# A change to a kernel

A Trainium2 kernel in raw Bass. Each change is traced through the code before it is run; then its result is given, and at the end why.

## The inputs

The reference program's inputs, by name, type and shape:

~~~text
x: float32 [2, 512, 1024]
ctx_4096: float32 [2, 1024, 1024]
L0_attn_Wq: float32 [1024, 1024]
L0_attn_Wk: float32 [1024, 256]
L0_attn_Wv: float32 [1024, 256]
L0_attn_Wo: float32 [1024, 1024]
L0_xattn_x1_scale: float32 [1]
L0_xattn_x1_zp: float32 [1]
L0_xattn_x2_scale: float32 [1]
L0_xattn_x2_zp: float32 [1]
L0_ffn_weight: float32 [1024, 1024]
L0_ffn_bias: float32 [1024]
~~~

## The kernel

This version passes the check below. Parts that the changes do not touch are left out, as marked.

~~~python
from contextlib import ExitStack
import numpy as np
import concourse.bass as bass
# ... lines 4 to 9 stand in the diff
P = 128
B, T, D = 2, 512, 1024
S2 = 1024
HEADS, KV, DH = 32, 8, 32
HG = HEADS // KV
HALF = DH // 2
KT = D // P
TT = T // P
NT = B * TT
NG = B * KV
VW = 2 * DH + 1
EPS = 1e-5
X_SCALE = 2.0 ** 6
W_SCALE = 2.0 ** 8
QK_SCALE = 2.0 ** 2
V_SCALE = 2.0 ** 4
P_LOG_SCALE = 12 * float(np.log(2.0))
# ... lines 27 to 29 left out
MAGIC = 1.5 * 2.0 ** 23
QMAX = 255.0
Q16MIN, Q16MAX, FRAC = -32768.0, 32767.0, 256.0
SEG = [0, 512, 1024, 896]
# ... lines 34 to 44 stand in the diff
    W_AT = np.cumsum([0] + [4 if p else 1 for p in PERMUTED]).tolist()
    with ExitStack() as es:
        def sb(name, shape, dt):
            return es.enter_context(nc.sbuf_tensor(name, shape, dt))
        def sem(name):
            return es.enter_context(nc.semaphore(name))
        xT = sb("xT", [P, 2, B * KT, T], F16)
# ... lines 52 to 54 left out
        x1 = wqx[:, :].rearrange("p (t n) -> p t n", t=NT)
        wo_reg = sb("wo_reg", [P, 2 * 8 * KT * P], F16)
        wo_sb = wo_reg[:, :].rearrange("p (s n k c) -> p s n k c", s=2, n=8, k=KT)
        ffT = wo_reg[:, :].rearrange("p (s k n) -> p s k n", s=2, k=KT)
# ... lines 59 to 61 left out
        vext = sb("vext", [P, TT, NG, VW], F16)
        rope = sb("rope", [P, 2, T], F32)
        ident = sb("ident", [P, P], F32)
        halves = sb("halves", [P, 4, P], F16)
        ident_h, ident_m, mask_s, mask_st = (halves[:, i, :] for i in range(4))
        ones_h = sb("ones_h", [P, P], F16)
        s1reg = sb("s1reg", [P, 8192], F32)
        stat = sb("stat", [P, NT, 2, 6], F32)
        mv = sb("mv", [P, NT, 2], F32)
        rt = sb("rt", [P, 6, NT], F32)
# ... lines 72 to 75 left out
        qs = sb("qs", [P, 20], F32)
# ... lines 77 to 79 left out
        ra = sb("ra", [P, 2, NT], F32)
# ... lines 81 to 88 left out
        xres = s1reg[:, 7168:8192].rearrange("p (s n) -> p s n", s=2)
        wkvf = wkv[:, :, :, :, :].rearrange("p s n k c -> p (s n k c)").bitcast(F32)
        ogrp = wkvf[:, 0:512].rearrange("p (t c) -> p t c", t=TT)
        osum = wkvf[:, 512:640].rearrange("p (t c) -> p t c", t=TT)
# ... lines 93 to 105 stand in the diff
        q2 = qstack[:, :, :].rearrange("p h t -> p (h t)").rearrange("p (k n) -> p k n", n=D)
        ps = es.enter_context(nc.psum_tensor("ps", [P, 8, 512], F32))
        st_ps = ps[:, 0:3, :].rearrange("p a n -> p (a n)")
        PV, OT, FILL, FLAG = 5, 6, 7, 0
# ... lines 110 to 121 left out
        norm_ready = sem("norm_ready")
# ... lines 123 to 134 left out
        pv_done, pvs_done, den_done = sem("pv_done"), sem("pvs_done"), sem("den_done")
        o_sum, o_norm = sem("o_sum"), sem("o_norm")
        ot_done, ot_hi, ot_lo = sem("ot_done"), sem("ot_hi"), sem("ot_lo")
        xres_in = [sem(f"xres_in{i}") for i in range(2)]
# ... lines 139 to 157 stand in the diff
        block = es.enter_context(nc.Block())
        def attention_c(eng, body):
# ... lines 160 to 171 left out
        def one(i):
            return bass.ds(i, 1)
# ... lines 174 to 177 left out
        def weight_parts(c, hl):
            reg, tile = (wkv, 2 * c) if c < 2 else (wq_sb, 2 * (c - 2)) if c < 6 else (wo_sb, 2 * (c - 6))
            src = wst[:, c % 2, :, :, :]
            if not PERMUTED[c]:
                return [(reg[:, hl, tile:tile + 2, :, :].rearrange("p n k c -> p (n k c)"),
                         src.rearrange("p n k c -> p (n k c)"))]
            return [(reg[:, hl, tile + n, :, 64 * f:64 * f + 64].rearrange("p k (h i) -> p k h i", h=HG),
                     src[:, n, :, :].rearrange("p k (h f i) -> p k h f i", h=HG, f=2)[:, :, :, f, :])
                    for n in range(2) for f in range(2)]
# ... lines 187 to 194 stand in the diff
            return ps[:, at:at + 2, :]
        def ctx_acc(t):
            return two_banks(4 if t < TT or t % 2 else 6)
        def ffn_acc(t):
# ... lines 199 to 216 stand in the diff
            return ap.rearrange("p a n -> p (a n)")
        @block.sync
        def _(sp):
            for t in range(TT):
                sp.dma_start(xin[:, t, :], x_tiles[:, t, :]).then_inc(xin_in[t], 16)
            for c in range(2):
                load_weight(sp, c)
            sp.dma_start(rope[:, :, :], rope_t.rearrange("s p t -> p s t")).then_inc(const_in, 16)
            sp.dma_start(halves[:, :, :], half_t.rearrange("s p t -> p s t")).then_inc(const_in, 16)
            for i, v in enumerate((s1, s2, z1, z2)):
                sp.dma_start(qs[:, i:i + 1], v.rearrange("(a n) -> a n", a=1).broadcast_to([P, 1])).then_inc(par_in, 16)
# ... lines 228 to 261 left out
            for u in range(2):
                sp.dma_start(xres[:, u, :], x_tiles[:, 0, 512 * u:512 * u + 512]).then_inc(xres_in[u], 16)
            def body_d(G, g, tail, ahead, p, u):
                if ahead:
                    maxima(G + 1, (g + 1) * HG)
                if not (isinstance(g, int) and g == 0):
                    sp.wait_ge(wo_added, g)
                    v = 1 - u
# ... lines 270 to 276 stand in the diff
            def ffn_tile(i):
                sp.dma_start(fw_slot(i), ffn_tiles[:, i, :]).then_inc(stage_in[i], 16)
            def residual(c):
# ... lines 280 to 286 stand in the diff
                ffn_tile(i)
            sp.dma_start(bqm, ffn_b.rearrange("(a n) -> a n", a=1).broadcast_to([P, D])).then_inc(bias_in, 16)
            residual(9)
# ... lines 290 to 305 stand in the diff
        def _(act):
            act.dma_start(ident[:, :], ident_t).then_inc(ident_in, 16)
            def rstd(i):
                act.wait_ge(var_ready, i + 1)
                cols = ln_cols(i)
                nc.scalar.activation(rt[:, 1, cols], rt[:, 0, cols], ACT.Sqrt).then_inc(std_ready, 1)
            def xt_high(t):
                for h in range(2):
                    act.wait_ge(xt_done, 2 * t + h + 1)
                    dst = xT[:, 0, KT * (t // TT) + 4 * h:KT * (t // TT) + 4 * h + 4, P * (t % TT):P * (t % TT) + P]
                    nc.scalar.activation(dst, ps[:, 2 * (t % 2) + h, :].rearrange("p (k n) -> p k n", k=4),
                                         ACT.Copy).then_inc(xt_hi, 1)
# ... lines 318 to 325 left out
            def v_high(t):
                act.wait_ge(v_done, t + 1)
                nc.scalar.activation(vext[:, t % TT, KV * (t // TT):KV * (t // TT) + KV, 0:DH],
                                     ps[:, 4 + t % 2, 0:256].rearrange("p (k d) -> p k d", k=KV), ACT.Copy,
                                     scale=V_SCALE / (X_SCALE * W_SCALE)).then_inc(v_hi, 1)
            def normalise(t):
                act.wait_ge(norm_ready, t // 2 + 1)
                nc.scalar.activation(xin[:, t % TT, :], xin[:, t % TT, :], ACT.Identity, scale=rt[:, 4, t:t + 1],
                                     bias=rt[:, 5, t:t + 1]).then_inc(xn_ready, 1)
# ... lines 335 to 385 left out
            def exp(G, j):
# ... lines 387 to 389 left out
                nc.scalar.activation(ebuf[:, j % 2, :], st_ps[:, 0:SCORES], ACT.Exp, scale=EXP_SCALE,
                                     bias=P_LOG_SCALE).then_inc(e_done, 1)
# ... lines 392 to 396 left out
            def pv_out(G, j):
                act.wait_ge(pv_done, G * 4 + (j + 1))
                if not (isinstance(G, int) and G == 0 and j < 2):
                    act.wait_ge(o_norm, G * 4 + (j - 1))
                nc.scalar.activation(pvs[:, j % 2, :, :], ps[:, PV, 0:TT * VW].rearrange("p (t c) -> p t c", t=TT),
                                     ACT.Copy).then_inc(pvs_done, 1)
            def ot_high(G):
                act.wait_ge(ot_done, G + 1)
                nc.scalar.activation(xT[:, 0, one(G), :], ps[:, OT:OT + 1, :], ACT.Copy).then_inc(ot_hi, 1)
            rope_high(10)
            max_row(0, True)
            rope_high(11)
# ... lines 409 to 416 stand in the diff
                    act.wait_ge(rope_mul, G + 12)
                nc.scalar.activation(qtile, ps[:, FILL, :], ACT.Copy).then_inc(q_out, 1)
            def body(G, g, tail, ahead, p=None, u=None):
                context = p is not None and not (isinstance(g, int) and g == 0)
# ... lines 421 to 444 left out
            act.wait_ge(par_ready, 1)
# ... lines 446 to 462 stand in the diff
                if t:
                    act.wait_ge(q1_sum, t)
                nc.scalar.activation(junk, q1[:, t % 2, :], ACT.Copy, accum_out=ra[:, 0, t:t + 1]).then_inc(q1_sum, 1)
            def q1t_copy(t):
                act.wait_ge(q1t_done, t + 1)
                b, tt = t // TT, t % TT
# ... lines 469 to 554 stand in the diff
            def link(ins):
                steps[0] += 1
                ins.then_inc(dve_step, 1)
                dve.wait_ge(dve_step, steps[0])
            def scalars():
                dve.wait_ge(par_in, 64)
                link(nc.vector.reciprocal(qs[:, 4:6], qs[:, 0:2]))
# ... lines 562 to 573 stand in the diff
                    link(nc.vector.bn_stats(stat[:, t, h, :], src[:, 512 * h:512 * h + 512]))
                link(nc.vector.bn_aggr(mv[:, t, :], stat[:, t, :, :]))
            def rstd(i, scale):
                c = ln_cols(i)
                nc.vector.tensor_scalar(rt[:, 0, c], mv[:, c, 1], EPS, None, ALU.add).then_inc(var_ready, 1)
                dve.wait_ge(std_ready, i + 1)
                link(nc.vector.reciprocal(rt[:, 2, c], rt[:, 1, c]))
                link(nc.vector.tensor_tensor(rt[:, 3, c], rt[:, 2, c], rt[:, 2, c], ALU.mult))
                link(nc.vector.tensor_tensor(rt[:, 3, c], rt[:, 3, c], rt[:, 0, c], ALU.mult))
                link(nc.vector.tensor_scalar(rt[:, 3, c], rt[:, 3, c], -0.5, 1.5, ALU.mult, ALU.add))
                link(nc.vector.scalar_tensor_tensor(rt[:, 4, c], rt[:, 2, c], scale, rt[:, 3, c], ALU.mult, ALU.mult))
                last = nc.vector.scalar_tensor_tensor(rt[:, 5, c], mv[:, c, 0], -1.0, rt[:, 4, c], ALU.mult, ALU.mult)
                if LN2 <= i < LN3:
                    link(last)
                    link(nc.vector.tensor_scalar(rt[:, 4, c], rt[:, 4, c], qs[:, 4:5], None, ALU.mult))
                    last = nc.vector.tensor_scalar(rt[:, 5, c], rt[:, 5, c], qs[:, 4:5], qs[:, 2:3], ALU.mult, ALU.add)
                last.then_inc(norm_ready, 1)
            def xt_low(t):
                for h in range(2):
                    dve.wait_ge(xt_hi, 2 * t + h + 1)
                    at = (slice(KT * (t // TT) + 4 * h, KT * (t // TT) + 4 * h + 4), slice(P * (t % TT), P * (t % TT) + P))
# ... lines 595 to 682 left out
            for n in range(4, 11):
# ... lines 684 to 688 left out
                if n + 2 < NCH:
# ... lines 690 to 699 stand in the diff
                    for k in i if ahead else ():
# ... lines 701 to 731 left out
            attention_d(dve, body_d)
# ... lines 733 to 747 stand in the diff
                                        ALU.subtract, ALU.mult).then_inc(cb_out, 1)
            def context_add(t):
                dve.wait_ge(xa_done, t + 1)
                dve.wait_ge(xa_prepared, t + 1)
                nc.vector.scalar_tensor_tensor(x1[:, t, :], flat(ctx_acc(t)), qs[:, 14:15], x1[:, t, :],
                                               ALU.mult, ALU.add).then_inc(xa_added, 1)
            def needs_low(b):
                dve.wait_ge(gram_done, b + 1)
                nc.vector.reduce_max(peak[:, b:b + 1], ps[:, FLAG, 0:P * (b + 1)], AX.X).then_inc(peak_done, 1)
                dve.wait_ge(peak_done, b + 1)
                nc.vector.tensor_scalar(ind[:, b:b + 1], peak[:, b:b + 1], 0.0, None, ALU.is_gt).then_inc(ind_ready, 1)
# ... lines 759 to 800 stand in the diff
                dve.wait_ge(wo_added, 2 * t + 2)
                stats(t, x1[:, t, :])
            def context_and_stats(t):
# ... lines 804 to 812 stand in the diff
            for t in range(TT):
                stats2(t)
# ... lines 815 to 885 stand in the diff
            for t in range(2, NT - 1):
# ... lines 887 to 890 left out
        def _(pool):
            nc.gpsimd.memset(vext[:, :, :, 2 * DH:VW], 1.0).then_inc(setup, 1)
# ... lines 893 to 941 left out
            def link(ins):
                steps[0] += 1
                ins.then_inc(pool_step, 1)
# ... lines 945 to 970 stand in the diff
            def xt(t):
# ... lines 972 to 1038 left out
            def values(G, j):
                low, before = pl_count(G, j)
# ... lines 1041 to 1043 left out
                for qt in range(TT):
                    for k in range(qt + 1):
                        at = SEG[k] + P * (qt - k)
# ... lines 1047 to 1158 left out
            def q1t(t):
                pe.wait_ge(q1_done, t + 1)
                if t:
                    pe.wait_ge(q1t_out, t)
                for k in range(KT):
                    last = nc.tensor.transpose(ps[:, 0, :].bitcast(F16)[:, P * k:P * k + P],
                                               q1[:, t % 2, P * k:P * k + P], ident_h)
                last.then_inc(q1t_done, 1)
# ... lines 1167 to 1178 left out
            def context(t):
                b, at = t // TT, slice(P * (t % TT), P * (t % TT) + P)
                pe.wait_ge(q1t_out, t + 1)
                if t == 0:
                    pe.wait_ge(cb_out, B)
                elif t == TT:
                    pe.wait_ge(wo_added, 2 * NT)
                else:
                    pe.wait_ge(xa_added, t if t < TT else t - 1)
                for k in range(KT):
                    for h in range(2):
# ... lines 1190 to 1227 stand in the diff
                mm(ps[:, FLAG, 256 + b:257 + b], ones_h[:, :], ind[:, b:b + 1], start=True, stop=True).then_inc(ind_sum, 1)
            def product(t, k, xs, ws, halves=range(2), **kw):
                b, at = t // TT, slice(P * (t % TT), P * (t % TT) + P)
                for h in halves:
# ... lines 1232 to 1242 stand in the diff
                    product(t, k, 0, 0, halves, start=(k == 0), stop=False)
            def low_products(t, low, halves=range(2)):
                if t % TT == 0:
                    pe.wait_ge(flag_ready, t // TT + 1)
                    low.append(pe.value_load(flag[0:1, t // TT:t // TT + 1]))
                with pe.If(low[-1] > 0):
                    for k in range(KT):
                        for xs, ws in ((0, 1), (1, 0), (1, 1)):
                            product(t, k, xs, ws, halves, start=False, stop=False)
                product(t, KT - 1, 0, 0, halves, start=False, stop=True).then_inc(acc_done, 1)
            def fixed_point(t, low, halves=range(2)):
                high_products(t, halves)
                low_products(t, low, halves)
            column_sums(0)
            out_transpose(NG - 1)
            for c in range(8, 16):
                pe.wait_ge(wo_added, max(c - 1, 8))
                t = P * (c // 2 - TT)
                if c == 8:
                    output(FILL, 1, slice(t, t + P), 0, range(KT - 1))
                    pe.wait_ge(ot_lo, NG)
                    output(FILL, 1, slice(t, t + P), 0, (KT - 1,)).then_inc(wo_done, 1)
                else:
# ... lines 1266 to 1322 stand in the diff
            low_products(TT, low)
            for t in range(TT + 1, NT - 1):
                fixed_point(t, low)
# ... lines 1326 to 1342 left out
INPUTS = ["x", "ctx_4096", "L0_attn_Wq", "L0_attn_Wk", "L0_attn_Wv", "L0_attn_Wo", "L0_xattn_x1_scale",
          "L0_xattn_x1_zp", "L0_xattn_x2_scale", "L0_xattn_x2_zp", "L0_ffn_weight", "L0_ffn_bias"]
def kernel(**inputs):
    import concourse.bacc as bacc
# ... lines 1347 to 1352 stand in the diff
    aps = [nc.dram_tensor("in_" + n, a.shape, mybir.dt.from_np(a.dtype), kind="ExternalInput").ap() for n, a in arrays.items()]
    out = nc.dram_tensor("out", (B, T, D), F32, kind="ExternalOutput").ap()
    build(nc, *aps, out)
    r = run_bass_kernel_spmd(nc, [{"in_" + n: a for n, a in arrays.items()}], core_ids=[0])
    return r.results[0]["out"]
~~~

## The check

Each version is built for the chip and then run in the instruction-level simulator with its race detector on. The run must end, and the outputs must be finite and agree with the reference within bounds. A version can fail by a data race, a semaphore race, a deadlock, NaN or inf, wrong values, a read of memory that it has not written, or a refusal by the build. The simulator fills memory that was never written with NaN and refuses most reads of bytes that still belong to an earlier tile. The race detector takes semaphore waits and drains, with what follows from them, as order. Queue order serves between TensorE's matmuls and transposes, except in the row-tile case below; on another engine it does not order a compute instruction's write after an earlier compute instruction's read, whatever the distance. It also counts as data races, when nothing orders them, two engines on one PSUM bank and 32-partition quadrant, reads included; two matmuls from different row tiles of one tiling mode into one bank and quadrant; and two Pool instructions in which different Q7 cores both read or both write the same 16 partitions, the cores being counted from each operand's start partition. A wait on an engine's compute instruction covers its earlier compute instructions. Most reads of SBUF or PSUM bytes last written under another tensor's name are refused, padding included.

## Change 1, to the kernel above

~~~diff
--- before.py
+++ after.py
@@ -4,6 +4,8 @@
 import concourse.mybir as mybir
 F32 = mybir.dt.float32
 F16 = mybir.dt.float16
+I16 = mybir.dt.int16
+U8 = mybir.dt.uint8
 ALU = mybir.AluOpType
 ACT = mybir.ActivationFunctionType
 AX = mybir.AxisListType
@@ -34,11 +36,11 @@
 SCORES = 1280
 QK_ROWS = 3 * DH
 ST_ROWS = QK_ROWS + 2
-def build(nc, x, ctx_in, wq, wk, wv, wo, s1, z1, s2, z2, ffn_w, ffn_b, rope_t, ident_t, half_t, out):
+def build(nc, x, ctx_in, wq, wk, wv, wo, s1, z1, s2, z2, ffn_wt, ffn_b, rope_t, ident_t, half_t, out):
     x_tiles = x.rearrange("b (t p) d -> p (b t) d", p=P)
     out_tiles = out.rearrange("b (t p) d -> p (b t) d", p=P)
     ctx_tiles = ctx_in.rearrange("b (k p) n -> p (b k) n", p=P)
-    ffn_tiles = ffn_w.rearrange("(n p) k -> p n k", p=P)
+    ffn_tiles = ffn_wt.rearrange("(k p) n -> p k n", p=P)
     w_src = [wk, wv] + [wq[:, 256 * c:256 * c + 256] for c in range(4)] + [wo[:, 256 * c:256 * c + 256] for c in range(4)]
     NCH = len(w_src)
     PERMUTED = [c == 0 or 2 <= c < 6 for c in range(NCH)]
@@ -93,13 +95,19 @@
         pvs = wkvf[:, 640:640 + 2 * TT * VW].rearrange("p (s t c) -> p s t c", s=2, t=TT)
         ctx_st = s1reg[:, 5120:7168].rearrange("p (s n) -> p s n", s=2)
         stage = s1reg[:, 0:4096].rearrange("p (s n) -> p s n", s=4)
-        xn = s1reg[:, 4096:6144].rearrange("p (s n) -> p s n", s=2)
+        acc16 = s1reg[:, 4096:5120].bitcast(I16).rearrange("p (s n) -> p s n", s=2)
+        out16 = s1reg[:, 5120:6144].bitcast(I16).rearrange("p (s n) -> p s n", s=2)
         tmp = s1reg[:, 6144:8192].rearrange("p (s n) -> p s n", s=2)
         qtile = wkvf[:, 1280:1792]
         ffn_out = [tmp[:, 0, :], tmp[:, 1, :], stage[:, 2, :], stage[:, 3, :]]
         fw_tiles = wkvf[:, 0:2048].rearrange("p (s n) -> p s n", s=2)
         junk = wkvf[:, 2048:2560].bitcast(F16)
         extra = wkvf[:, 2560:3584]
+        xq16 = wkvf[:, 0:1024].bitcast(I16).rearrange("p (s n) -> p s n", s=2)
+        bq16 = wkvf[:, 1024:1536].bitcast(I16)
+        bytes8 = wkvf[:, 3584:4096].bitcast(U8).rearrange("p (s n) -> p s n", s=2)
+        vbits = vext[:, :, :, :].rearrange("p t g c -> p (t g c)")[:, 0:4 * D].bitcast(I16).rearrange("p (s n) -> p s n", s=4)
+        fbits = s1reg[:, 4096:6144].bitcast(I16).rearrange("p (s n) -> p s n", s=4)
         cbz = kreg[:, 0:2048].rearrange("p (b n) -> p b n", b=B)
         bqm = kreg[:, 2048:3072]
         q1 = kreg[:, 3072:4096].bitcast(F16).rearrange("p (s n) -> p s n", s=2)
@@ -139,19 +147,18 @@
         wo_done, wo_added = sem("wo_done"), sem("wo_added")
         ctx_in = [sem(f"ctx_in{i}") for i in range(2)]
         stage_in = [sem(f"stage_in{i}") for i in range(8)]
-        ctx_affine, ctx_round, ctx_done = sem("ctx_affine"), sem("ctx_round"), sem("ctx_done")
+        ctx_byte, ctx_done = sem("ctx_byte"), sem("ctx_done")
         ln_affine = sem("ln_affine")
-        q1_round, q1_done = sem("q1_round"), sem("q1_done")
+        q1_done = sem("q1_done")
         q1_sum, q1t_done, q1t_out = sem("q1_sum"), sem("q1t_done"), sem("q1t_out")
         cb_done, cb_out = sem("cb_done"), sem("cb_out")
         xa_done, xa_prepared, xa_added = sem("xa_done"), sem("xa_prepared"), sem("xa_added")
-        fw_clip, fw_round = sem("fw_clip"), sem("fw_round")
-        fw_pool = sem("fw_pool")
+        fw_pool, fw_dve = sem("fw_pool"), sem("fw_dve")
+        fw_hi, fw_lo = sem("fw_hi"), sem("fw_lo")
         ft_done, ft_hi, ft_lo = sem("ft_done"), sem("ft_hi"), sem("ft_lo")
-        xq_clip, xq_round = sem("xq_clip"), sem("xq_round")
         par_ready, xn_ready, bias_in = sem("par_ready"), sem("xn_ready"), sem("bias_in")
-        acc_done, acc_scaled, out_clipped, out_scaled = sem("acc_done"), sem("acc_scaled"), sem("out_clipped"), sem("out_scaled")
-        out_pool, out_dve = sem("out_pool"), sem("out_dve")
+        acc_done, acc_floor, out_biased = sem("acc_done"), sem("acc_floor"), sem("out_biased")
+        out_dve = sem("out_dve")
         out_written = [sem(f"out_written{i}") for i in range(4)]
         gram_done = sem("gram_done")
         peak_done, ind_ready, ind_sum, flag_ready = sem("peak_done"), sem("ind_ready"), sem("ind_sum"), sem("flag_ready")
@@ -187,8 +194,10 @@
         def ln_cols(i):
             return slice(*LN_STEPS[i])
         FIRST_SCORES = {(8, 0): (0,), (8, 1): (1,), (9, 0): (2, 3), (9, 1): (4,), (10, 0): (5, 6), (10, 1): (7,)}
-        LN_STEPS = [(0, 2), (2, 4), (4, 6), (6, 8), (0, 4), (4, 6), (6, 8), (0, 4), (4, 8)]
-        LN2, LN2_45, LN2_67, LN3, LN3_B1 = range(4, 9)
+        LN_STEPS = [(0, 2), (2, 4), (4, 6), (6, 8), (0, 4), (4, 6), (6, 8), (0, 4), (4, 6), (6, 8)]
+        LN2, LN2_45, LN2_67, LN3, LN3_45, LN3_67 = range(4, 10)
+        def ln_step(base, t):
+            return base + (0 if t < TT else 1 if t < 6 else 2)
         def pl_count(G, j):
             return pl_done[j % 2], G * 2 + j // 2
         def two_banks(at):
@@ -199,18 +208,15 @@
             return two_banks(4 if t % 2 else 6)
         def fw_slot(i):
             return stage[:, i, :] if i < 4 else fw_tiles[:, i - 4, :] if i < 6 else extra if i == 6 else tmp[:, 0, :]
-        FT_ORDER = [0, 1, 2, 3, 4, 5, 8, 6, 7, 9, 10, 11, 12, 13, 14, 15]
-        def ft_units(tile):
-            return 2 * FT_ORDER.index(tile) + 2
-        def ft_bank(n):
-            return 1 + n % 3
-        def ft_dst(n, hl):
-            tile, ks = FT_ORDER[n // 2], slice(4 * (n % 2), 4 * (n % 2) + 4)
-            if tile < KT:
-                return ffT[:, hl, ks, P * tile:P * tile + P]
-            t = tile - KT
+        def fw_bits(k):
+            return vbits[:, k, :] if k < 4 else fbits[:, k - 4, :]
+        def ft_bank(t):
+            return 1 + t % 3
+        def ft_dst(t, hl):
             b = t // TT
-            return xT[:, hl, KT * b + ks.start:KT * b + ks.stop, P * (t % TT):P * (t % TT) + P]
+            return xT[:, hl, KT * b:KT * b + KT, P * (t % TT):P * (t % TT) + P]
+        def ft_bits(t):
+            return ps[:, ft_bank(t), :].bitcast(I16).rearrange("p (k n) -> p k n", k=KT)
         def half(h):
             return slice(512 * h, 512 * h + 512)
         def flat(ap):
@@ -270,7 +276,7 @@
                     sp.dma_start(xres[:, v:v + 1, :], x_tiles[:, one(p + u), 512 * v:512 * v + 512]).then_inc(xres_in[v], 16)
                 for e in range(2):
                     if not (isinstance(g, int) and g == 0):
-                        sp.wait_ge(ctx_done, g * 2 + (e - 1))
+                        sp.wait_ge(ctx_byte, g * 2 + (e - 1))
                     sp.dma_start(ctx_st[:, e:e + 1, :], ctx_tiles[:, one(g * 2 + e), :]).then_inc(ctx_in[e], 16)
             sp.wait_ge(scr_written, 32 * (NG + 4))
             attention_d(sp, body_d)
@@ -280,7 +286,7 @@
                 sp.wait_ge(wo_added, c - 1)
                 sp.dma_start(xres[:, c % 2, :], x_tiles[:, c // 2, 512 * (c % 2):512 * (c % 2) + 512]).then_inc(xres_in[c % 2], 16)
             def output_tile(t):
-                sp.wait_ge(out_pool, t + 1)
+                sp.wait_ge(out_dve, t + 1)
                 sp.dma_start(out_tiles[:, t, :], ffn_out[t % 4]).then_inc(out_written[t % 4], 16)
             sp.wait_ge(pv_done, 4 * NG)
             for i in range(4):
@@ -290,16 +296,15 @@
             sp.wait_ge(ot_done, NG)
             for i in range(4, 7):
                 ffn_tile(i)
-            sp.wait_ge(ctx_done, 2 * KT)
+            sp.wait_ge(ctx_byte, 2 * KT)
             ffn_tile(7)
             for c in range(10, 16):
                 residual(c)
-            for t in range(NT - 2):
+            for t in range(NT - 1):
                 output_tile(t)
             for h in range(2):
-                sp.wait_ge(out_dve, h + 1)
+                sp.wait_ge(out_dve, NT + h)
                 sp.dma_start(out_tiles[:, NT - 1, half(h)], ffn_out[3][:, half(h)]).then_inc(out_written[3], 16)
-            output_tile(NT - 2)
             for i in range(4):
                 sp.wait_ge(out_written[i], 48 if i == 3 else 32)
         @block.scalar
@@ -409,8 +414,10 @@
             act.wait_ge(w_lo, W_AT[NCH])
             def ctx(i, e, visit):
                 act.wait_ge(ctx_in[e], visit)
-                nc.scalar.activation(ctx_st[:, e, :], ctx_st[:, e, :], ACT.Identity, scale=qs[:, 5:6],
-                                     bias=qs[:, 3:4]).then_inc(ctx_affine, 1)
+                if not (isinstance(visit, int) and visit == 16):
+                    act.wait_ge(ctx_done, i - 1)
+                nc.scalar.activation(bytes8[:, e, :], ctx_st[:, e, :], ACT.Identity, scale=qs[:, 5:6],
+                                     bias=qs[:, 3:4]).then_inc(ctx_byte, 1)
             def q_copy(G):
                 act.wait_ge(proj_done, G + 13)
                 if not (isinstance(G, int) and G == 0):
@@ -446,17 +453,21 @@
             attention_d(act, body)
             pv_out(NG - 1, 3)
             ot_high(NG - 1)
-            def ln_apply(n):
-                t = n % NT
-                step = (LN3 + t // TT) if n >= NT else LN2 if t < TT else LN2_45 if t < 6 else LN2_67
-                act.wait_ge(norm_ready, step + 1)
-                if n == 0:
-                    act.wait_ge(ctx_done, 16)
-                if n >= NT + 2:
-                    act.wait_ge(ft_done, ft_units(KT + n - NT - 2))
-                elif n >= 2:
-                    act.wait_ge(q1_done, n - 1)
-                nc.scalar.activation(xn[:, n % 2, :], x1[:, t, :], ACT.Identity, scale=rt[:, 4, t:t + 1],
+            def ln_q1(t):
+                act.wait_ge(norm_ready, ln_step(LN2, t) + 1)
+                if t < 2:
+                    act.wait_ge(ctx_done, 15 + t)
+                else:
+                    act.wait_ge(q1_done, t - 1)
+                nc.scalar.activation(bytes8[:, t % 2, :], x1[:, t, :], ACT.Identity, scale=rt[:, 4, t:t + 1],
+                                     bias=rt[:, 5, t:t + 1]).then_inc(ln_affine, 1)
+            def ln_xq(t):
+                act.wait_ge(norm_ready, ln_step(LN3, t) + 1)
+                if t == 0:
+                    act.wait_ge(fw_dve, 1)
+                elif t >= 2:
+                    act.wait_ge(ft_done, t - 1)
+                nc.scalar.activation(xq16[:, t % 2, :], x1[:, t, :], ACT.Identity, scale=rt[:, 4, t:t + 1],
                                      bias=rt[:, 5, t:t + 1]).then_inc(ln_affine, 1)
             def q1_total(t):
                 act.wait_ge(q1_done, t + 1)
@@ -469,86 +480,89 @@
                 nc.scalar.activation(xT[:, 0, KT * b:KT * b + KT, P * tt:P * tt + P],
                                      ps[:, 0, :].bitcast(F16).rearrange("p (k n) -> p k n", k=KT),
                                      ACT.Copy).then_inc(q1t_out, 1)
-            def ft_high(n):
-                act.wait_ge(ft_done, n + 1)
-                nc.scalar.activation(ft_dst(n, 0), ps[:, ft_bank(n), :].rearrange("p (k n) -> p k n", k=4),
-                                     ACT.Identity, bias=qs[:, 12:13]).then_inc(ft_hi, 1)
-            def acc_scale(t):
+            def weight_int_high(k):
+                if k == 0:
+                    act.wait_ge(wo_done, 2 * NT)
+                if k < 4:
+                    act.wait_ge(fw_pool, k + 1)
+                else:
+                    act.wait_ge(fw_dve, k - 3)
+                nc.scalar.activation(ffT[:, 0, k, :], fw_bits(k), ACT.Copy).then_inc(fw_hi, 1)
+            def ft_high(t):
+                act.wait_ge(ft_done, t + 1)
+                nc.scalar.activation(ft_dst(t, 0), ft_bits(t), ACT.Copy).then_inc(ft_hi, 1)
+            def acc_shift(t):
                 act.wait_ge(acc_done, t + 1)
-                if t >= 4:
-                    act.wait_ge(out_written[t % 4], 16)
-                nc.scalar.activation(ffn_out[t % 4], flat(ffn_acc(t)), ACT.Identity, scale=1.0 / FRAC,
-                                     bias=qs[:, 13:14]).then_inc(acc_scaled, 1)
-            def acc_scale_half(h):
+                if t == 0:
+                    act.wait_ge(fw_lo, KT)
+                if t >= 2:
+                    act.wait_ge(out_biased, t - 1)
+                nc.scalar.activation(acc16[:, t % 2, :], flat(ffn_acc(t)), ACT.Identity, scale=1.0 / FRAC,
+                                     bias=qs[:, 13:14]).then_inc(acc_floor, 1)
+            def acc_shift_half(h):
                 t = NT - 1
                 act.wait_ge(acc_done, t + 1 + h)
                 if h == 0:
-                    act.wait_ge(out_written[t % 4], 16)
-                nc.scalar.activation(ffn_out[t % 4][:, half(h)], ffn_acc(t)[:, h, :], ACT.Identity, scale=1.0 / FRAC,
-                                     bias=qs[:, 13:14]).then_inc(acc_scaled, 1)
-            def out_scale(t):
-                act.wait_ge(out_clipped, t + 1)
-                nc.scalar.activation(ffn_out[t % 4], ffn_out[t % 4], ACT.Copy, scale=1.0 / FRAC).then_inc(out_scaled, 1)
-            def copies(first, last):
-                for n in range(first, last):
-                    ft_high(n)
+                    act.wait_ge(out_biased, t - 1)
+                nc.scalar.activation(acc16[:, t % 2, half(h)], ffn_acc(t)[:, h, :], ACT.Identity, scale=1.0 / FRAC,
+                                     bias=qs[:, 13:14]).then_inc(acc_floor, 1)
             for e in range(2):
                 ctx(14 + e, e, 16 * KV)
             rstd(LN2)
-            ln_apply(0)
+            ln_q1(0)
+            ln_q1(1)
             q1_total(0)
-            ln_apply(1)
             q1_total(1)
-            ln_apply(2)
+            q1t_copy(0)
+            ln_q1(2)
+            q1t_copy(1)
+            ln_q1(3)
+            q1_total(2)
+            q1t_copy(2)
+            q1_total(3)
+            q1t_copy(3)
             rstd(LN2_45)
-            for t in range(4):
-                q1t_copy(t)
-                q1_total(t + 2)
-                if t < 3:
-                    ln_apply(t + 3)
-            copies(0, 2)
+            ln_q1(4)
+            ln_q1(5)
+            q1_total(4)
             q1t_copy(4)
+            q1_total(5)
             rstd(LN2_67)
-            copies(2, 4)
-            ln_apply(6)
+            ln_q1(6)
+            ln_q1(7)
             q1t_copy(5)
-            ln_apply(7)
             q1_total(6)
-            copies(4, 6)
+            rstd(LN3)
             q1t_copy(6)
             q1_total(7)
-            copies(6, 8)
             q1t_copy(7)
-            copies(8, 10)
-            rstd(LN3)
-            ln_apply(NT)
-            copies(10, 12)
-            ln_apply(NT + 1)
-            copies(12, 14)
-            ln_apply(NT + 2)
-            copies(14, 18)
-            rstd(LN3_B1)
-            copies(18, 20)
-            ln_apply(NT + 3)
-            copies(20, 22)
-            ln_apply(NT + 4)
-            copies(22, 24)
-            ln_apply(NT + 5)
-            copies(24, 26)
-            ln_apply(NT + 6)
-            copies(26, 28)
-            ln_apply(NT + 7)
-            acc_scale(0)
-            copies(28, 30)
-            acc_scale(1)
-            copies(30, 32)
-            for t in range(2, NT - 1):
-                out_scale(t - 2)
-                acc_scale(t)
-            out_scale(NT - 3)
-            acc_scale_half(0)
-            acc_scale_half(1)
-            out_scale(NT - 2)
+            ln_xq(0)
+            ln_xq(1)
+            for k in range(4):
+                weight_int_high(k)
+            ft_high(0)
+            ln_xq(2)
+            ft_high(1)
+            ln_xq(3)
+            for k in range(4, KT):
+                weight_int_high(k)
+            ft_high(2)
+            rstd(LN3_45)
+            ft_high(3)
+            ln_xq(4)
+            ln_xq(5)
+            rstd(LN3_67)
+            ft_high(4)
+            ln_xq(6)
+            ft_high(5)
+            ln_xq(7)
+            acc_shift(0)
+            ft_high(6)
+            ft_high(7)
+            for t in range(1, NT - 1):
+                acc_shift(t)
+            acc_shift_half(0)
+            acc_shift_half(1)
         @block.vector
         def _(dve):
             steps = [0]
@@ -562,12 +576,11 @@
                 link(nc.vector.tensor_scalar(qs[:, 6:8], qs[:, 2:4], MAGIC, MAGIC, ALU.add, ALU.subtract))
                 link(nc.vector.tensor_scalar(qs[:, 6:8], qs[:, 6:8], 0.0, QMAX, ALU.max, ALU.min))
                 link(nc.vector.tensor_tensor(qs[:, 8:10], qs[:, 2:4], qs[:, 6:8], ALU.subtract))
-                link(nc.vector.tensor_scalar(qs[:, 10:12], qs[:, 6:8], MAGIC, None, ALU.add))
-                link(nc.vector.memset(qs[:, 12:13], -MAGIC))
                 link(nc.vector.memset(qs[:, 13:14], -(FRAC - 1) / (2 * FRAC)))
                 link(nc.vector.tensor_tensor(qs[:, 14:15], qs[:, 0:1], qs[:, 1:2], ALU.mult))
                 link(nc.vector.tensor_scalar(qs[:, 15:16], qs[:, 9:10], float(S2), None, ALU.mult))
                 link(nc.vector.tensor_tensor(qs[:, 16:17], qs[:, 9:10], qs[:, 14:15], ALU.mult))
+                link(nc.vector.tensor_scalar(qs[:, 18:19], qs[:, 16:17], -1.0, None, ALU.mult))
                 nc.vector.tensor_tensor(qs[:, 17:18], qs[:, 8:9], qs[:, 14:15], ALU.mult).then_inc(par_ready, 1)
             def stats(t, src):
                 for h in range(2):
@@ -690,10 +703,8 @@
                     weight_low(n + 2)
             rotate_b(11)
             def ctx(i, e):
-                dve.wait_ge(ctx_affine, i + 1)
-                nc.vector.tensor_scalar(ctx_st[:, e, :], ctx_st[:, e, :], MAGIC, MAGIC, ALU.add, ALU.max).then_inc(ctx_round, 1)
-                dve.wait_ge(ctx_round, i + 1)
-                nc.vector.tensor_scalar(q2[:, one(i), :], ctx_st[:, e:e + 1, :], MAGIC + QMAX, qs[:, 11:12], ALU.min,
+                dve.wait_ge(ctx_byte, i + 1)
+                nc.vector.tensor_scalar(q2[:, one(i), :], bytes8[:, e:e + 1, :], qs[:, 7:8], None,
                                         ALU.subtract).then_inc(ctx_done, 1)
             def attention(G, g, tail, ahead, context, late=lambda: None, middle=lambda: None):
                 def ahead_max(*i):
@@ -733,15 +744,13 @@
             wo_add(7, 1, FILL, 64)
             inverse_sum(NG - 1, 3)
             ot_low(NG - 1)
-            def q1_steps(t):
-                a = xn[:, t % 2, :]
+            def q1_zero_point(t):
                 dve.wait_ge(ln_affine, t + 1)
-                nc.vector.tensor_scalar(a, a, MAGIC, MAGIC, ALU.add, ALU.max).then_inc(q1_round, 1)
-                dve.wait_ge(q1_round, t + 1)
                 if t >= 2:
                     dve.wait_ge(q1t_done, t - 1)
                     dve.wait_ge(q1_sum, t - 1)
-                nc.vector.tensor_scalar(q1[:, t % 2, :], a, MAGIC + QMAX, qs[:, 10:11], ALU.min, ALU.subtract).then_inc(q1_done, 1)
+                nc.vector.tensor_scalar(q1[:, t % 2, :], bytes8[:, t % 2, :], qs[:, 6:7], None,
+                                        ALU.subtract).then_inc(q1_done, 1)
             def columns(b):
                 dve.wait_ge(cb_done, b + 1)
                 nc.vector.tensor_scalar(cbz[:, b, :], flat(two_banks(4)), qs[:, 15:16], qs[:, 17:18],
@@ -759,42 +768,39 @@
             def set_flag(b):
                 dve.wait_ge(ind_sum, b + 1)
                 nc.vector.tensor_copy(flag[:, b:b + 1], ps[:, FLAG, 256 + b:257 + b]).then_inc(flag_ready, 1)
-            def clip_round(ap, scale, clip_sem, n, round_sem):
-                nc.vector.tensor_scalar(ap, ap, scale, Q16MIN, ALU.mult, ALU.max).then_inc(clip_sem, 1)
-                dve.wait_ge(clip_sem, n)
-                return nc.vector.tensor_scalar(ap, ap, Q16MAX, MAGIC, ALU.min, ALU.add).then_inc(round_sem, 1)
-            def bias_steps():
+            def bias_int():
                 dve.wait_ge(bias_in, 16)
-                link(nc.vector.tensor_scalar(bqm, bqm, FRAC, Q16MIN, ALU.mult, ALU.max))
-                link(nc.vector.tensor_scalar(bqm, bqm, Q16MAX, MAGIC, ALU.min, ALU.add))
-                link(nc.vector.tensor_scalar(bqm, bqm, 2 * MAGIC, None, ALU.subtract))
-            def xq_steps(t):
-                dve.wait_ge(ln_affine, NT + t + 1)
-                nc.vector.tensor_scalar(xn[:, t % 2, :], xn[:, t % 2, :], Q16MIN, Q16MAX, ALU.max, ALU.min).then_inc(xq_clip, 1)
-                dve.wait_ge(xq_clip, t + 1)
-                nc.vector.tensor_scalar(xn[:, t % 2, :], xn[:, t % 2, :], MAGIC, None, ALU.add).then_inc(xq_round, 1)
-            def ft_low(n):
-                dve.wait_ge(ft_hi, n + 1)
-                nc.vector.scalar_tensor_tensor(ft_dst(n, 1), ps[:, ft_bank(n), :].rearrange("p (k n) -> p k n", k=4), MAGIC,
-                                               ft_dst(n, 0), ALU.subtract, ALU.subtract).then_inc(ft_lo, 1)
+                dve.wait_ge(fw_dve, 2)
+                link(nc.vector.tensor_scalar(bq16, bqm, FRAC, None, ALU.mult))
+            def weight_int(k):
+                dve.wait_ge(stage_in[k], 16)
+                if k == 4:
+                    dve.wait_ge(ctx_done, 2 * KT)
+                nc.vector.tensor_scalar(fw_bits(k), fw_slot(k), FRAC, None, ALU.mult).then_inc(fw_dve, 1)
+            def weight_int_low(k):
+                dve.wait_ge(fw_hi, k + 1)
+                nc.vector.tensor_tensor(ffT[:, 1, k, :], fw_bits(k), ffT[:, 0, k, :], ALU.subtract).then_inc(fw_lo, 1)
+            def ft_low(t):
+                dve.wait_ge(ft_hi, t + 1)
+                nc.vector.tensor_tensor(ft_dst(t, 1), ft_bits(t), ft_dst(t, 0), ALU.subtract).then_inc(ft_lo, 1)
             def layer_out(t):
-                a = ffn_out[t % 4]
-                dve.wait_ge(acc_scaled, t + 1)
-                link(nc.vector.tensor_scalar(a, a, MAGIC, MAGIC + Q16MIN, ALU.add, ALU.max))
-                link(nc.vector.scalar_tensor_tensor(a, a, MAGIC + Q16MAX, bqm, ALU.min, ALU.add))
-                nc.vector.tensor_scalar(a, a, Q16MIN, Q16MAX, ALU.max, ALU.min).then_inc(out_clipped, 1)
+                dve.wait_ge(acc_floor, t + 1)
+                nc.vector.tensor_tensor(out16[:, t % 2, :], acc16[:, t % 2, :], bq16, ALU.add).then_inc(out_biased, 1)
+                dve.wait_ge(out_biased, t + 1)
+                if t >= 4:
+                    dve.wait_ge(out_written[t % 4], 16)
+                nc.vector.scalar_tensor_tensor(ffn_out[t % 4], out16[:, t % 2, :], 1.0 / FRAC, x1[:, t, :],
+                                               ALU.mult, ALU.add).then_inc(out_dve, 1)
             def layer_out_half(h):
                 t = NT - 1
-                a = ffn_out[t % 4][:, half(h)]
-                dve.wait_ge(acc_scaled, t + 1 + h)
-                link(nc.vector.tensor_scalar(a, a, MAGIC, MAGIC + Q16MIN, ALU.add, ALU.max))
-                link(nc.vector.scalar_tensor_tensor(a, a, MAGIC + Q16MAX, bqm[:, half(h)], ALU.min, ALU.add))
-                link(nc.vector.tensor_scalar(a, a, Q16MIN, Q16MAX, ALU.max, ALU.min))
-                nc.vector.scalar_tensor_tensor(a, a, 1.0 / FRAC, x1[:, t, half(h)],
-                                               ALU.mult, ALU.add).then_inc(out_dve, 1)
-            def weight_round(i):
-                dve.wait_ge(stage_in[i], 16)
-                clip_round(fw_slot(i), FRAC, fw_clip, i + 1, fw_round)
+                dve.wait_ge(acc_floor, t + 1 + h)
+                nc.vector.tensor_tensor(out16[:, t % 2, half(h)], acc16[:, t % 2, half(h)], bq16[:, half(h)],
+                                        ALU.add).then_inc(out_biased, 1)
+                dve.wait_ge(out_biased, t + 1 + h)
+                if h == 0:
+                    dve.wait_ge(out_written[t % 4], 16)
+                nc.vector.scalar_tensor_tensor(ffn_out[t % 4][:, half(h)], out16[:, t % 2, half(h)], 1.0 / FRAC,
+                                               x1[:, t, half(h)], ALU.mult, ALU.add).then_inc(out_dve, 1)
             def output_add(c):
                 wo_add(c, c % 2, FILL - c % 2, 16 * (c // 2 + 1))
             def stats2(t):
@@ -804,9 +810,6 @@
                 context_add(t)
                 dve.wait_ge(xa_added, t + 1)
                 stats(t, x1[:, t, :])
-            def lows(first, last):
-                for n in range(first, last):
-                    ft_low(n)
             ctx(14, 0)
             ctx(15, 1)
             columns(0)
@@ -815,71 +818,58 @@
             rstd(LN2, 1.0)
             output_add(8)
             columns(1)
-            q1_steps(0)
+            q1_zero_point(0)
+            q1_zero_point(1)
             output_add(9)
             stats2(4)
-            weight_round(0)
-            q1_steps(1)
             output_add(10)
-            weight_round(1)
+            q1_zero_point(2)
+            weight_int(4)
             output_add(11)
+            q1_zero_point(3)
             stats2(5)
             rstd(LN2_45, 1.0)
-            q1_steps(2)
             output_add(12)
-            weight_round(2)
-            q1_steps(3)
-            weight_round(3)
             context_and_stats(0)
+            q1_zero_point(4)
             output_add(13)
             stats2(6)
-            q1_steps(4)
             context_and_stats(1)
-            weight_round(4)
+            q1_zero_point(5)
             output_add(14)
-            weight_round(5)
-            q1_steps(5)
+            weight_int(5)
+            weight_int(6)
             context_and_stats(2)
             output_add(15)
-            lows(0, 2)
             stats2(7)
             rstd(LN2_67, 1.0)
-            lows(2, 4)
-            q1_steps(6)
             context_and_stats(3)
-            q1_steps(7)
-            lows(4, 6)
+            q1_zero_point(6)
+            q1_zero_point(7)
+            rstd(LN3, FRAC)
+            weight_int(7)
             context_and_stats(4)
-            lows(6, 8)
+            for k in range(4):
+                weight_int_low(k)
             context_and_stats(5)
-            lows(8, 10)
-            rstd(LN3, FRAC)
-            xq_steps(0)
-            lows(10, 12)
+            ft_low(0)
+            ft_low(1)
             context_and_stats(6)
-            lows(12, 14)
-            xq_steps(1)
-            lows(14, 16)
+            for k in range(4, KT):
+                weight_int_low(k)
             context_and_stats(7)
-            lows(16, 18)
-            xq_steps(2)
-            rstd(LN3_B1, FRAC)
-            lows(18, 20)
-            xq_steps(3)
-            lows(20, 22)
-            xq_steps(4)
-            lows(22, 24)
-            xq_steps(5)
-            lows(24, 26)
+            rstd(LN3_45, FRAC)
+            ft_low(2)
+            rstd(LN3_67, FRAC)
+            ft_low(3)
             needs_low(0)
             set_flag(0)
-            xq_steps(6)
-            lows(26, 28)
-            bias_steps()
-            xq_steps(7)
-            lows(28, 30)
+            bias_int()
+            ft_low(4)
+            ft_low(5)
             layer_out(0)
-            lows(30, 32)
+            ft_low(6)
+            ft_low(7)
             needs_low(1)
             layer_out(1)
             set_flag(1)
@@ -945,26 +935,20 @@
                 pool.wait_ge(pool_step, steps[0])
             def corrections(t):
                 pool.wait_ge(q1_sum, t + 1)
-                link(nc.gpsimd.tensor_tensor(ra[:, 1, t:t + 1], ra[:, 0, t:t + 1], qs[:, 16:17], ALU.mult))
+                link(nc.gpsimd.tensor_tensor(ra[:, 1, t:t + 1], ra[:, 0, t:t + 1], qs[:, 18:19], ALU.mult))
                 pool.wait_ge(ln_affine, t + 1)
-                link(nc.gpsimd.tensor_tensor(x1[:, t, :], x1[:, t, :], ra[:, 1, t:t + 1].broadcast_to([P, D]), ALU.subtract))
+                link(nc.gpsimd.tensor_scalar(x1[:, t, :], x1[:, t, :], 1.0, ra[:, 1, t:t + 1], ALU.mult, ALU.add))
                 pool.wait_ge(cb_out, t // TT + 1)
                 nc.gpsimd.tensor_tensor(x1[:, t, :], x1[:, t, :], cbz[:, t // TT, :], ALU.subtract).then_inc(xa_prepared, 1)
-            def residual_add(t):
-                pool.wait_ge(out_scaled, t + 1)
-                nc.gpsimd.tensor_tensor(ffn_out[t % 4], ffn_out[t % 4], x1[:, t, :], ALU.add).then_inc(out_pool, 1)
-            def weight_round(i):
-                w = fw_slot(i)
-                pool.wait_ge(stage_in[i], 16)
-                link(nc.gpsimd.tensor_scalar(w, w, FRAC, Q16MIN, ALU.mult, ALU.max))
-                nc.gpsimd.tensor_scalar(w, w, Q16MAX, MAGIC, ALU.min, ALU.add).then_inc(fw_pool, 1)
+            def weight_int(k):
+                pool.wait_ge(stage_in[k], 16)
+                if k == 0:
+                    pool.wait_ge(pv_done, 4 * NG)
+                nc.gpsimd.tensor_scalar(fw_bits(k), fw_slot(k), FRAC, 0.0, ALU.mult, ALU.add).then_inc(fw_pool, 1)
+            for k in range(4):
+                weight_int(k)
             for t in range(NT):
-                if t == 6:
-                    weight_round(6)
                 corrections(t)
-            weight_round(7)
-            for t in range(NT - 1):
-                residual_add(t)
         @block.tensor
         def _(pe):
             mm = nc.tensor.matmul
@@ -1190,38 +1174,29 @@
                         last = mm(ctx_acc(t)[:, h, :], xT[:, 0, KT * b + k, at], q2[:, KT * b + k, 512 * h:512 * h + 512],
                                   start=(k == 0), stop=(k == KT - 1))
                 last.then_inc(xa_done, 1)
-            def ft(tile, src):
-                for h in range(2):
-                    n = ft_units(tile) - 2 + h
-                    if n >= 3:
-                        pe.wait_ge(ft_lo, n - 2)
-                    for k in range(4):
-                        last = nc.tensor.transpose(ps[:, ft_bank(n), P * k:P * k + P],
-                                                   src[:, P * (4 * h + k):P * (4 * h + k) + P], ident[:, :])
-                    last.then_inc(ft_done, 1)
-            def weight_transpose(i):
-                if i < 6:
-                    pe.wait_ge(fw_round, i + 1)
-                else:
-                    pe.wait_ge(fw_pool, i - 5)
-                ft(i, fw_slot(i))
             def xqt(t):
-                pe.wait_ge(xq_round, t + 1)
-                ft(KT + t, xn[:, t % 2, :])
+                pe.wait_ge(ln_affine, NT + t + 1)
+                if t >= 3:
+                    pe.wait_ge(ft_lo, t - 2)
+                bits = xq16[:, t % 2, :].bitcast(F16)
+                for k in range(KT):
+                    last = nc.tensor.transpose(ps[:, ft_bank(t), :].bitcast(F16)[:, P * k:P * k + P],
+                                               bits[:, P * k:P * k + P], ident_h)
+                last.then_inc(ft_done, 1)
             def gram(b, low, last=False):
-                for k in range(KT):
-                    g = mm(ps[:, FLAG, P * b:P * b + P], low(k), low(k), start=(gram_steps[b] == 0 and k == 0),
-                           stop=(last and k == KT - 1))
+                for i in range(KT):
+                    g = mm(ps[:, FLAG, P * b:P * b + P], low(i), low(i), start=(gram_steps[b] == 0 and i == 0),
+                           stop=(last and i == KT - 1))
                 gram_steps[b] += 1
                 if last:
                     g.then_inc(gram_done, 1)
-            def gram_weight(i):
-                pe.wait_ge(ft_lo, ft_units(i))
-                gram(0, lambda k: ffT[:, 1, k, P * i:P * i + P])
+            def gram_weight(k):
+                pe.wait_ge(fw_lo, k + 1)
+                gram(0, lambda i: ffT[:, 1, k, P * i:P * i + P])
             def gram_x(t):
                 b, at = t // TT, slice(P * (t % TT), P * (t % TT) + P)
-                pe.wait_ge(ft_lo, ft_units(KT + t))
-                gram(b, lambda k: xT[:, 1, KT * b + k, at], last=(t % TT == TT - 1))
+                pe.wait_ge(ft_lo, t + 1)
+                gram(b, lambda i: xT[:, 1, KT * b + i, at], last=(t % TT == TT - 1))
             gram_steps = [0, 0]
             def sum_flags(b):
                 pe.wait_ge(ind_ready, b + 1)
@@ -1232,11 +1207,11 @@
                     last = mm(ffn_acc(t)[:, h, :], xT[:, xs, KT * b + k, at], ffT[:, ws, k, 512 * h:512 * h + 512], **kw)
                 return last
             def high_products(t, halves=range(2)):
-                pe.wait_ge(ft_lo, ft_units(KT + t))
+                pe.wait_ge(ft_lo, t + 1)
                 if t == 0:
-                    pe.wait_ge(ft_lo, ft_units(KT - 1))
+                    pe.wait_ge(fw_lo, KT)
                 if t >= 2:
-                    pe.wait_ge(acc_scaled, t - 1)
+                    pe.wait_ge(acc_floor, t - 1)
                 else:
                     pe.wait_ge(xa_added, NT - 1 + t)
                 for k in range(KT - 1):
@@ -1266,57 +1241,46 @@
                     output(FILL - c % 2, 1, slice(t, t + P), c % 2, range(KT)).then_inc(wo_done, 1)
                 if c == 8:
                     column_sums(1)
-                if c == 15:
-                    weight_transpose(0)
-                if c >= 11:
-                    q1t(c - 11)
+                if 9 <= c < 13:
+                    q1t(c - 9)
+                if c == 14:
+                    q1t(4)
                 if c >= 12:
                     context(c - 12)
-            weight_transpose(1)
             q1t(5)
             context(4)
-            weight_transpose(2)
             q1t(6)
             context(5)
-            weight_transpose(3)
             q1t(7)
             context(6)
-            weight_transpose(4)
+            for k in range(4):
+                gram_weight(k)
             context(7)
-            weight_transpose(5)
-            gram_weight(0)
             xqt(0)
-            gram_weight(1)
-            gram_weight(2)
-            weight_transpose(6)
-            gram_weight(3)
-            gram_weight(4)
-            weight_transpose(7)
             xqt(1)
+            xqt(2)
+            for k in range(4, KT):
+                gram_weight(k)
+            gram_x(0)
             high_products(0)
-            gram_weight(5)
-            gram_weight(6)
-            gram_x(0)
-            xqt(2)
-            gram_weight(7)
+            xqt(3)
             gram_x(1)
-            xqt(3)
             high_products(1)
             gram_x(2)
+            gram_x(3)
             xqt(4)
-            gram_x(3)
+            sum_flags(0)
             low = []
+            low_products(0, low)
             xqt(5)
-            sum_flags(0)
-            low_products(0, low)
             gram_x(4)
             low_products(1, low)
-            xqt(6)
             gram_x(5)
             fixed_point(2, low)
+            xqt(6)
             xqt(7)
+            fixed_point(3, low)
             gram_x(6)
-            fixed_point(3, low)
             gram_x(7)
             high_products(TT)
             sum_flags(1)
@@ -1347,6 +1311,7 @@
     from concourse.bass_utils import run_bass_kernel_spmd
     nc = bacc.Bacc("TRN2", target_bir_lowering=False, num_devices=1)
     arrays = {name: np.ascontiguousarray(inputs[name]) for name in INPUTS}
+    arrays["L0_ffn_weight"] = np.ascontiguousarray(arrays["L0_ffn_weight"].T)
     arrays["rope"] = rope_tables()
     arrays["identity"] = np.eye(P, dtype=np.float32)
     arrays["halves"] = constant_halves()
~~~

### Trace

1. Hunks in order.
   - New I16 and U8 dtypes; `ffn_wt` replaces `ffn_w`, viewed as (k p) n.
   - New views: `acc16` is s1reg 4096:5120, `out16` is 5120:6144, `xq16` is wkvf 0:1024, `bq16` is 1024:1536, `bytes8` is 3584:4096. `vbits` lies in vext, `fbits` in s1reg 4096:6144.
   - Semaphores are swapped: `ctx_byte`, `fw_dve`, `fw_hi`, `fw_lo`, `acc_floor`, `out_biased`.
   - LN3 is split into three steps. ft banks go per tile, 1+t%3. SP waits move to `ctx_byte` and `out_dve`.
   - ACT, DVE, Pool and PE programs are reordered. Weight transposes vanish, activations are transposed as 16-bit patterns, and the host transposes the weight.

2. View sizes. wkvf has 4096 fp32 columns. `bytes8` is 2048 bytes, two slots of 1024. `xq16` slots are 512 fp32 columns each. vext holds 4*16*65 = 4160 halves against 4096 used. `fbits` slots start at 4096, 4608, 5120, 5632. Everything fits under its own tensor's name.

3. Context bytes. ACT writes `bytes8[:, e]` after `ctx_done >= i-1`, which is DVE's read of item i-2. SP reloads `ctx_st` slot e after `ctx_byte >= 2g+e-1`: for g=1, e=0 that is 1, ACT's first read. The final visit is 128, so its wait is kept. Were the Wv weights under `bytes8` still needed? `v_high` makes ACT wait on `v_done` before this. `ln_q1(0)` and `ln_q1(1)` wait on ctx_done 15 and 16, matching slots 0 and 1; later ones wait on q1_done t-1.

4. Weights. Pool k=0..3 waits for the stage and for `pv_done, 4 * NG` before overwriting vext. DVE k=4 writes 4096:4608 after ctx_done 16, and k=6 and 7 cover ctx_st slot 0, also finished. Slot 7 is tmp 0, equal to ctx_st slot 1; SP waits on ctx_byte 16, and DVE no longer reads ctx_st. ACT writes ffT after wo_done 16, so wo_sb is no longer read. fw_dve values 1..4 match DVE order 4,5,6,7.

5. wkvf overlap. `xq16` covers fw slot 4; `ln_xq(0)` waits on fw_dve 1, the conversion of slot 4. `bq16` covers slot 5; `bias_int` waits on fw_dve 2. `ln_xq(t)` for t>=2 waits on ft_done t-1, the transpose of t-2.

6. Does gram_weight(0) overwrite bank 0 before ACT copies q1t(7)? It now precedes `context(7)`, which held the q1t_out 8 wait. It waits on fw_lo 1, DVE's low waits on fw_hi 1, and ACT issues `weight_int_high(0)` after `q1t_copy(7)`. A wait on that instruction covers earlier ones, so the bank is free. Later, gram_x(4) follows low_products(0), whose flag wait covers DVE's bank 0 reads. Its start clears bits only after group 0 has been read.

7. Deadlock walk, first part. At c=9, q1t(0) needs q1_done 1. At c=11, q1t(2) needs q1_zero_point(2), behind output_add(10), whose product is from c=10. At c=12, q1t(3) needs q1_zero_point(3), behind output_add(11), from c=11; ACT has made ln_q1(3) by then. rstd(LN2_45) on ACT follows q1t_copy(3), reachable. At c=14, q1t(4) needs q1_zero_point(4), behind context 0 from c=12. q1_zero_point(5) follows context 1 from c=13.

8. Deadlock walk, middle. DVE rstd(LN3) is var_ready 8, behind q1_zero_point(7), which needs ln_affine 8, q1t_done 6 and q1_sum 6. ACT issues all its parts before its own rstd(LN3), and q1t(5) needs only q1t_out 5. PE context(6) needs xa_added 5, before DVE's lows. Lows 0..3 need ACT highs, which need only norm_ready 8, fw_dve 1 and Pool's four. context(7) needs xa_added 6, after those lows, and the grams on PE have then passed.

9. Deadlock walk, end. xqt(2) needs ln_xq(2), after ft_high(0). DVE lows 4..7 follow context 6 on hand. xqt(3) follows high_products(0), needing fw_lo 8 and xa_added 7. gram_x(3) needs ft_low(3), after rstd(LN3_67); ACT reaches that step after ln_xq(5), which needs ft_done 4 only. high_products(3) needs acc_floor 2, after ft_high(7), and xqt(7) is issued before it. No cycle.

10. FFN output buffers. `acc_shift(0)` overwrites fbits after fw_lo 8. acc16 slot reuse waits on out_biased t-1, the add of t-2. For out16, DVE's write at t follows its own read at t-2; is queue order all there is? The wait `dve.wait_ge(out_biased, t + 1)` inside tile t-1 is on an add issued after that read, so it covers it. ffn_out slots 2 and 3 were read by Pool, covered through fw_pool and fw_hi. Output counts: 7 whole tiles, then NT+0 = 8 and NT+1 = 9; out_written slot 3 reaches 48.

11. PSUM for ft. Banks 1..3; xqt(t) for t>=3 waits on ft_lo t-2. ft_high overwrites xT after context(7), by PE order behind ft_done. Narrow PSUM writes are transposes only, unit step and even length, which the Trainium skill's PSUM page allows; narrow reads by ACT and DVE are legal there.

12. Values. ffT[p,k,n] equals W[n, k*128+p], as before. int16 minus its fp16 rounding is small and exact in fp16. Gram per k covers all columns i, so a nonzero low is still found. qs 18 is the negated qs 16, and Pool multiplies by 1.0 and adds: the same correction. The integer writes on ACT (those with the floor bias among them), DVE and Pool need round-to-nearest and saturation; the Trainium skill does not say, so this stays open.

13. `xqt` views int16 as F16: -1 is 0xFFFF, a NaN pattern. If transpose moved values by arithmetic, this would spoil them. The skill's PSUM page says transposes write the input dtype uncast, and the result is read back as I16, so no instruction computes on it as fp16. Whether a finiteness check looks at the transpose output is not printed.

14. Weighing. Every order traced closes, and no count disagrees. The riskiest new access is gram_weight(0) into bank 0, closed by `pe.wait_ge(fw_lo, k + 1)` through ACT's order. What remains is NaN bit patterns through the transpose first, then integer rounding. A pass is forecast.

Verdict before the run: it passes the check (chance of passing: 71 in 100).

### Result

The version passed the check. It also gave the right result on a Trainium2 chip.

## Why change 1 passed

A near version deadlocked:

~~~text
DeadlockException: Deadlock detected!
simulate(): machine quiescent with 43 timeline(s) still parked — deadlock:
  core 0 I-1175: parked on SemWait { wait: SyncWait { sync_type: semaphore, id: 112, ant_name: Some("var_ready"), wait_mode: sem_ge_imm, wait_value: Some(6), wait_reg: None }, receive_overhead_ns: 8 }
  core 0 I-2532: parked on SemWait { wait: SyncWait { sync_type: semaphore, id: 167, ant_name: Some("ln_affine"), wait_mode: sem_ge_imm, wait_value: Some(4), wait_reg: None }, receive_overhead_ns: 11 }
[cut]
~~~

From that version to this one (the hunks that bear on the fault; 4 others are left out):

~~~diff
--- before.py
+++ after.py
@@ -513,15 +513,15 @@
             ln_q1(1)
             q1_total(0)
+            q1_total(1)
             q1t_copy(0)
             ln_q1(2)
-            q1_total(1)
-            rstd(LN2_45)
             q1t_copy(1)
             ln_q1(3)
             q1_total(2)
             q1t_copy(2)
-            ln_q1(4)
             q1_total(3)
             q1t_copy(3)
+            rstd(LN2_45)
+            ln_q1(4)
             ln_q1(5)
             q1_total(4)
@@ -820,23 +820,23 @@
             columns(1)
             q1_zero_point(0)
+            q1_zero_point(1)
             output_add(9)
-            q1_zero_point(1)
             stats2(4)
+            output_add(10)
             q1_zero_point(2)
-            output_add(10)
             weight_int(4)
+            output_add(11)
             q1_zero_point(3)
-            output_add(11)
             stats2(5)
             rstd(LN2_45, 1.0)
-            weight_int(5)
             output_add(12)
+            context_and_stats(0)
             q1_zero_point(4)
-            context_and_stats(0)
             output_add(13)
             stats2(6)
+            context_and_stats(1)
             q1_zero_point(5)
-            context_and_stats(1)
             output_add(14)
+            weight_int(5)
             weight_int(6)
             context_and_stats(2)
@@ -1242,22 +1242,24 @@
                 if c == 8:
                     column_sums(1)
-                if c >= 11:
-                    q1t(c - 11)
+                if 9 <= c < 13:
+                    q1t(c - 9)
+                if c == 14:
+                    q1t(4)
                 if c >= 12:
                     context(c - 12)
             q1t(5)
             context(4)
+            q1t(6)
             context(5)
-            q1t(6)
+            q1t(7)
             context(6)
-            q1t(7)
             for k in range(4):
                 gram_weight(k)
             context(7)
-            for k in range(4, KT):
-                gram_weight(k)
             xqt(0)
             xqt(1)
             xqt(2)
+            for k in range(4, KT):
+                gram_weight(k)
             gram_x(0)
             high_products(0)
~~~

The version holds because ACT's `ln_q1(3)` now comes before `rstd(LN2_45)`, and because the waits of `q1t_copy(3)`, which also precedes it now, can be met without DVE's `rstd(LN2_45, 1.0)`.

The near version put `rstd(LN2_45)` after `q1_total(1)`. There `act.wait_ge(var_ready, i + 1)` asks for 6, since LN2_45 is 5. That matches I-1175. DVE raises var_ready to 6 only in its own `rstd(LN2_45, 1.0)`, which stands behind `q1_zero_point(3)`. That step waits for ln_affine 4, as I-2532 does, and only ACT's `ln_q1(3)`, queued behind the parked wait, supplies it. The cycle has two members. The message names both semaphores and values; the two functions follow from the code.

Moving the ACT line alone to its present place, behind `q1t_copy(3)`, would not have been enough (not run). In the near version PE reaches `q1t(3)` at c=14, after wo_added 13, that is after `output_add(12)`, which DVE issues behind `rstd(LN2_45, 1.0)`. `if 9 <= c < 13:` puts `q1t(3)` at c=12, where wo_added 11 suffices. `q1_zero_point(3)` now stands behind `output_add(11)` but still ahead of `rstd(LN2_45, 1.0)`, and its own waits (ln_affine 4, q1t_done 2, q1_sum 2) are met without that step, so ACT's `q1t_copy(3)` can finish.

The rule comes from the code and the message: in-order engine programs must not each wait on an increment queued behind the other's wait.

The trace in hindsight. Step 7 decided it: it placed `q1t(3)` at c=12, behind `output_add(11)`, with `ln_q1(3)` made by then.

Step 8, "q1t(5) needs only q1t_out 5": false; it also waits for q1_done 6. Step 8, highs "need only norm_ready 8, fw_dve 1 and Pool's four": false; `weight_int_high(0)` also waits for wo_done 16, and `q1t_copy(7)` ahead of it needs q1t_done 8. Step 9, ln_xq(5) "needs ft_done 4 only": false; it also waits for norm_ready 9. All these waits are met, so the conclusion stands.

Step 2's fit in wkvf rested on left-out lines. The pass and the chip run settle both open doubts for the tested inputs: integer rounding and NaN patterns through the transpose. No second fault was named.

To carry over. When a statistics handshake such as `rstd` is moved in programs shared by ACT, DVE and PE, list what each engine queues before its half, and check that no wait there needs an increment that another engine issues only after its own half.
